# Attention logits rebuilt as paired half-height matmuls, with the PSUM layout, eviction and top-k head order changed to match

A Trainium2 kernel in raw Bass, reviewed for correctness before it was run.

## The reference

~~~python
import numpy as np
import jax
import jax.numpy as jnp
def _softmax(x, axis=-1):
    return jax.nn.softmax(x, axis=axis)
def _gelu(x):
    return jax.nn.gelu(x, approximate=True)
def _silu(x):
    return jax.nn.silu(x)
def _sigmoid(x):
    return jax.nn.sigmoid(x)
def _layernorm(x, axis=-1, eps=1e-05):
    m = jnp.mean(x, axis=axis, keepdims=True)
    v = jnp.var(x, axis=axis, keepdims=True)
    return (x - m) / jnp.sqrt(v + eps)
def _scatter_add(tgt, idx, src, axis=0):
    return tgt.at[idx].add(src)
def _segment_sum(src, seg, n):
    return jax.ops.segment_sum(src, seg, n)
kernel_name = 'mk_sandwich_d1_jaxref_r4_b2c2d7'
def setup_inputs(seed: int=0):
    np.random.seed(seed)
    _w = jnp.asarray
    def _L0_attn_setup():
        import jax, jax.numpy as jnp
        import numpy as np
        import math
        B, T, D = (4, 1024, 512)
        H = 16
        HD = D // H
        L = 64
        K_TOP = 4
        key = jax.random.key(seed)
        ks = jax.random.split(key, 10)
        lim = 1.0 / math.sqrt(D)
        u = lambda k, shape: jax.random.uniform(k, shape, jnp.float32, -lim, lim)
        return {'hidden_states': jax.random.normal(ks[0], (B, T, D), jnp.float32), 'Wq': u(ks[1], (D, D)), 'bq': u(ks[2], (D,)), 'Wk': u(ks[3], (D, D)), 'bk': u(ks[4], (D,)), 'Wv': u(ks[5], (D, D)), 'bv': u(ks[6], (D,)), 'Wo': u(ks[7], (D, D)), 'bo': u(ks[8], (D,)), 'latent_keys': jax.random.normal(ks[9], (L, D), jnp.float32) * 0.1}
    _L0_attn_in = _L0_attn_setup()
    def _L0_ffn_setup():
        import jax, jax.numpy as jnp
        import numpy as np
        D_MODEL = 512
        D_EXPERT = 2048
        EPS = 1e-08
        def ternary_quant(w):
            scale = jnp.mean(jnp.abs(w)) + EPS
            q = jnp.clip(jnp.round(w / scale), -1.0, 1.0) * scale
            return w + jax.lax.stop_gradient(q - w)
        key = jax.random.key(seed)
        k_x, k_up, k_gate, k_down = jax.random.split(key, 4)
        std_in = 1.0 / np.sqrt(D_MODEL)
        std_exp = 1.0 / np.sqrt(D_EXPERT)
        return {'x': jax.random.normal(k_x, (4, 512, D_MODEL), dtype=jnp.float32), 'W_up': jax.random.normal(k_up, (D_EXPERT, D_MODEL), dtype=jnp.float32) * std_in, 'W_gate': jax.random.normal(k_gate, (D_EXPERT, D_MODEL), dtype=jnp.float32) * std_in, 'W_down': jax.random.normal(k_down, (D_MODEL, D_EXPERT), dtype=jnp.float32) * std_exp}
    _L0_ffn_in = _L0_ffn_setup()
    _d = {'L0_attn_hidden_states': _L0_attn_in['hidden_states'], 'L0_attn_Wq': _L0_attn_in['Wq'], 'L0_attn_bq': _L0_attn_in['bq'], 'L0_attn_Wk': _L0_attn_in['Wk'], 'L0_attn_bk': _L0_attn_in['bk'], 'L0_attn_Wv': _L0_attn_in['Wv'], 'L0_attn_bv': _L0_attn_in['bv'], 'L0_attn_Wo': _L0_attn_in['Wo'], 'L0_attn_bo': _L0_attn_in['bo'], 'L0_attn_latent_keys': _L0_attn_in['latent_keys'], 'L0_ffn_W_up': _L0_ffn_in['W_up'], 'L0_ffn_W_gate': _L0_ffn_in['W_gate'], 'L0_ffn_W_down': _L0_ffn_in['W_down']}
    _x0 = _d['L0_attn_hidden_states']
    _d['L0_attn_hidden_states'] = jax.random.normal(jax.random.fold_in(jax.random.key(seed), 1), (2, 2048, 512), dtype=_x0.dtype)
    del _x0
    return _d
def reference(L0_attn_hidden_states, L0_attn_Wq, L0_attn_bq, L0_attn_Wk, L0_attn_bk, L0_attn_Wv, L0_attn_bv, L0_attn_Wo, L0_attn_bo, L0_attn_latent_keys, L0_ffn_W_up, L0_ffn_W_gate, L0_ffn_W_down):
    def _L0_attn_ref(hidden_states, Wq, bq, Wk, bk, Wv, bv, Wo, bo, latent_keys):
        import jax, jax.numpy as jnp
        import numpy as np
        import math
        B, T, D = (4, 1024, 512)
        H = 16
        HD = D // H
        L = 64
        K_TOP = 4
        b, t, d = hidden_states.shape
        Q = (hidden_states @ Wq.T + bq).reshape(b, t, H, HD).transpose(0, 2, 1, 3)
        K = (hidden_states @ Wk.T + bk).reshape(b, t, H, HD).transpose(0, 2, 1, 3)
        V = (hidden_states @ Wv.T + bv).reshape(b, t, H, HD).transpose(0, 2, 1, 3)
        latent = latent_keys.reshape(L, H, HD)
        attn_logits = jnp.einsum('bhtd,lhd->bhtl', Q, latent) / math.sqrt(HD)
        topk_logits, topk_idx = jax.lax.top_k(attn_logits, K_TOP)
        attn_weights = jax.nn.softmax(topk_logits, axis=-1)
        latent_h = latent.transpose(1, 0, 2)
        selected = latent_h[jnp.arange(H)[None, :, None, None], topk_idx]
        weighted = jnp.einsum('bhtk,bhtkd->bhtd', attn_weights, selected)
        attn_output = (weighted + V).transpose(0, 2, 1, 3).reshape(b, t, d)
        return attn_output @ Wo.T + bo
    def _L0_ffn_ref(x, W_up, W_gate, W_down):
        import jax, jax.numpy as jnp
        import numpy as np
        D_MODEL = 512
        D_EXPERT = 2048
        EPS = 1e-08
        def ternary_quant(w):
            scale = jnp.mean(jnp.abs(w)) + EPS
            q = jnp.clip(jnp.round(w / scale), -1.0, 1.0) * scale
            return w + jax.lax.stop_gradient(q - w)
        wu = ternary_quant(W_up)
        wg = ternary_quant(W_gate)
        wd = ternary_quant(W_down)
        up = jnp.einsum('bsd,ed->bse', x, wu)
        gate = jnp.einsum('bsd,ed->bse', x, wg)
        hidden = jax.nn.silu(up) * gate
        return jnp.einsum('bse,de->bsd', hidden, wd)
    x = L0_attn_hidden_states
    x = x + _layernorm(_L0_attn_ref(_layernorm(x, axis=-1), L0_attn_Wq, L0_attn_bq, L0_attn_Wk, L0_attn_bk, L0_attn_Wv, L0_attn_bv, L0_attn_Wo, L0_attn_bo, L0_attn_latent_keys), axis=-1)
    x = x + _layernorm(_L0_ffn_ref(_layernorm(x, axis=-1), L0_ffn_W_up, L0_ffn_W_gate, L0_ffn_W_down), axis=-1)
    return x
_drawn_inputs = setup_inputs
def setup_inputs(seed=0):
    import zlib
    import numpy as np
    out = dict(_drawn_inputs(seed))
    spreads = {}
    factors = {'L0_attn_bq': 3.303}
    for name, (base, spread) in spreads.items():
        noise = np.random.default_rng([zlib.crc32(name.encode()), seed]).standard_normal(out[name].shape)
        drawn = base * np.exp(spread * noise) if base else spread * noise
        out[name] = jnp.asarray(drawn.astype(out[name].dtype))
    for name, factor in factors.items():
        out[name] = (out[name] * factor).astype(out[name].dtype)
    return out
~~~

## The kernel before

This version passed the check below.

Parts that the change does not touch are left out, as marked.

~~~python
from contextlib import ExitStack
import concourse.bass as bass
from concourse import mybir
ALU = mybir.AluOpType
ACT = mybir.ActivationFunctionType
AX = mybir.AxisListType
F32 = mybir.dt.float32
F16 = mybir.dt.float16
U32 = mybir.dt.uint32
RMAX = bass.bass_isa.ReduceOp.max
RADD = bass.bass_isa.ReduceOp.add
P = 128
D = 512
KD = D // P
H = 16
HD = D // H
NL = 64
TOPK = 4
E = 2048
NE = E // P
TT = 4
CH = TT * P
PADS = 8 - TOPK
LW = NL + PADS
EPS = 1e-5
QEPS = 1e-8
PAD = -3.0e38
HIT = -1.0e30
XS = 2.0 ** 11
WS = 2.0 ** 13
AS = 2.0 ** 5
PROJ = AS / (XS * WS)
PS = 2.0 ** 11
HS = 2.0 ** -26
TINY = 2.0 ** -100
LOGITS = (0, 2, 1, 3, 4, 5, 6, 7)
def pe_order(kind):
    att, ffn = kind != "tail", kind != "first"
    o = []
    if kind == "first":
        o += [("WT", 0, n) for n in range(KD)]
    if att:
        o += [("Q", 0, m) for m in range(KD)]
        o += [("L", 0, n) for n in LOGITS[:4]]
        if kind == "first":
            o += [("WT", 0, n) for n in range(KD, 3 * KD)]
        o += [("L", 0, n) for n in LOGITS[4:]]
    if ffn:
        o += [("DN", -1, 0), ("DN", -1, 1)]
    if att:
        o += [("VW", 0, m) for m in range(KD)]
    if kind == "last":
        return o + [("WO", 0, t) for t in range(TT)] + [("DN", -1, 2), ("DN", -1, 3)]
    if ffn:
        o += [("DN", -1, 2)]
    if att:
        o += [("WO", 0, 0), ("WO", 0, 1), ("WO", 0, 2)]
    if ffn:
        o += [("DN", -1, 3)]
    if att:
        o += [("WO", 0, 3)]
    return o
def ring_plan(kind):
    if kind == "first":
        seq = pe_order(kind)
        shift = -len(seq) % 4
        return {job: ((n + shift) % 4, seq[n - 4] if n >= 4 else None) for n, job in enumerate(seq)}
    if kind == "tail":
        before = [(w, c - 1, n) for w, c, n in pe_order("last")[-4:]]
    else:
        before = [("WO", -1, 1), ("WO", -1, 2), ("WO", -1, 3), ("WO", -1, 3)]
    seq = before + pe_order(kind)
    return {seq[n]: (n % 4, seq[n - 4]) for n in range(4, len(seq))}
def build(nc, x, Wq, bq, Wv, bv, Wo, bo, lat, Wu, Wg, Wd, out):
    NCH = x.shape[0] * x.shape[1] // CH
    with ExitStack() as ctx:
        def sb(name, shape, dt=F32):
            return ctx.enter_context(nc.sbuf_tensor(name, shape, dt))
        def sem(name):
            return ctx.enter_context(nc.semaphore(name))
        TU = sb("TU", [P, KD * E], F16)
        TG = sb("TG", [P, KD * E], F16)
        TD = sb("TD", [P, NE * D], F16)
# ... lines 84 to 86 left out
        wT = [[sb(f"w{w}_{s}", [P, KD, D], F16) for s in ("hi", "lo")] for w in ("q", "v", "o")]
        latL = [sb(f"latL_{s}", [P, KD, 4 * NL], F16) for s in ("hi", "lo")]
        latV = [sb(f"latV_{s}", [P, H // 2, 2 * HD], F16) for s in ("hi", "lo")]
        bo_b = sb("bo_b", [P, D])
# ... lines 91 to 94 left out
        XT = sb("XT", [P, 2, KD, CH], F16)
        qaT = [sb(f"qaT_{s}", [P, KD, CH], F16) for s in ("hi", "lo")]
        Lb = sb("Lb", [P, 2, H, LW])
        Lr = sb("Lr", [P, H, LW])
        PT = sb("PT", [P, 2, 8, CH], F16)
# ... lines 100 to 153 left out
        ug = ctx.enter_context(nc.psum_tensor("ug", [P, 4, CH], F32))
        ring = ctx.enter_context(nc.psum_tensor("ring", [P, 4, CH], F32))
        PER = {}
# ... lines 157 to 199 left out
        FREED = {"Q": (q32_ready, KD), "L": (l_ready, 8),
# ... lines 201 to 220 left out
        ASUM_DVE = (0, 1, 2, 3)
        AHEAD = 3
        BELOW_DVE = (0, 1, 2, 3, 8, 16, 17, 18, 19, 20, 21, 22, 23)
        BELOW_ACT = (5, 7, 9, 11, 13, 15)
# ... lines 225 to 252 left out
        WSCALE = (0, 2, 3)
        block = ctx.enter_context(nc.Block())
        @block.sync
        def _(sp):
# ... lines 257 to 265 left out
            for s in range(2):
                sp.dma_start(latr[NL * s:NL * s + NL, :], lat).then_inc(aw_loaded[3], 16)
            sp.dma_start(bqc[:, :], bq.rearrange("(m p) -> p m", p=P), allow_slow_non_contiguous=True).then_inc(aw_loaded[4], 16)
            load_ffn(0, Wu, 0, 1, 2, 3)
# ... lines 270 to 278 left out
            def body(i, kind, att, ffn, nxt):
# ... lines 280 to 337 left out
                if kind == "last":
                    for t in range(TT):
                        t2(0, t)
                if ffn and nxt:
                    reload(2)
                if ffn:
                    out(2)
                if nxt:
                    t2(0, 0)
                    t2(0, 1)
                if ffn and nxt:
                    reload(3)
                if ffn:
# ... lines 351 to 355 left out
        def _(pe):
            def body(i, kind, att, ffn, nxt):
                plan = plans[kind]
                j = i - 1
                def bank_of(what, c, n):
                    bank, before = plan[(what, c, n)]
                    if before:
                        pk, pc, pn = before
                        s, per = FREED[pk]
                        if pk == "L":
                            pn = LOGITS.index(pn)
                        wait(pe, s, i + pc, per, pn + 1)
                    return bank
                def weights(w):
                    pe.wait_ge(aw_loaded[w], 16)
                    for m in range(KD):
                        bank = bank_of("WT", 0, KD * w + m)
                        for k in range(KD):
                            last = pe.transpose(ring[:, bank, k * P:(k + 1) * P],
                                                raw_a[w][:, m * D + k * P:m * D + (k + 1) * P], id32[:, :])
                        last.then_inc(wt_done, 1)
                def latents():
                    pe.wait_ge(aw_loaded[3], 32)
                    for g in range(KD):
                        last = pe.transpose(ug[:, 0, g * NL:(g + 1) * NL], latr[0:NL, g * P:(g + 1) * P],
                                            id32[0:NL, 0:NL])
                    last.then_inc(lat_done, 1)
                def ternary(n):
                    if n == 0:
                        pe.wait_ge(idents, 2)
                        pe.wait_ge(lat_lo, 1)
                    pe.wait_ge(tern_ready, n + 1)
                    if n >= 2:
                        pe.wait_ge(tp_evicted, n - 1)
                    for b in range(8):
                        o = ((b % 4) * 2 + b // 4) if n < 16 else b
                        last = pe.transpose(tpb[n % 2][:, o * P:(o + 1) * P], tern[n][:, b * P:(b + 1) * P], id16[:, :])
                    last.then_inc(tp_done, 1)
                def project(w, bank, m, stop):
                    n = 0
                    for k in range(KD):
                        for a, b in ((0, 0), (0, 1), (1, 0)):
                            n += 1
                            last = pe.matmul(ring[:, bank, :], wT[w][a][:, k, m * P:(m + 1) * P], XT[:, b, k, :],
                                             start=(n == 1), stop=(stop and n == 3 * KD), skip_group_check=not stop)
                    return last
                def q(m):
                    bank = bank_of("Q", 0, m)
                    if m == 0:
                        for s in range(2):
                            wait(pe, x_t[s], i, 32, 32)
                        if kind == "first":
                            pe.wait_ge(wt_lo, KD)
                    project(0, bank, m, True).then_inc(q_done, 1)
                def logits(*tiles):
                    for b, t in [(b, t) for b in range(2) for t in tiles]:
                        bank = bank_of("L", 0, 2 * t + b)
                        if t == 0:
                            wait(pe, q_lo, i, KD - 1, b + 2)
                            if b:
                                wait(pe, q_lo3, i, 1, 1)
                            if kind == "first" and b == 0:
                                pe.wait_ge(lat_lo, 1)
                        for g in (2 * b, 2 * b + 1):
                            for n, (a, c) in enumerate(((0, 0), (0, 1), (1, 0))):
                                last = pe.matmul(ring[:, bank, (g % 2) * 256:(g % 2) * 256 + 256],
                                                 qaT[a][:, g, t * P:(t + 1) * P], latL[c][:, g, :],
                                                 start=(n == 0), stop=(n == 2))
                        last.then_inc(l_done, 1)
                def vw(m):
                    bank = bank_of("VW", 0, m)
                    if m == 0 and kind == "first":
                        pe.wait_ge(wt_lo, 3 * KD)
                    project(1, bank, m, False)
                    if m == 0:
                        wait(pe, p_t, i, 16 * TT, 16 * TT)
                        if kind == "first":
                            pe.wait_ge(lat_lo, 2)
                    for n, (a, c) in enumerate(((0, 0), (0, 1), (1, 0))):
                        for s in range(2):
                            last = pe.matmul(ring[64 * s:64 * s + 64, bank, :], latV[a][:, 2 * m + s, :],
                                             PT[:, c, 2 * m + s, :], start=False, stop=(n == 2), skip_group_check=True)
                    last.then_inc(vw_done, 1)
                def wo(t):
                    bank = bank_of("WO", 0, t)
                    n = 0
                    for k in range(KD):
                        if t == 0:
                            wait(pe, a_lo, i, KD, k + 1)
                        for a, b in ((0, 0), (0, 1), (1, 0)):
                            n += 1
                            last = pe.matmul(ring[:, bank, :], qaT[a][:, k, t * P:(t + 1) * P], wT[2][b][:, k, :],
                                             start=(n == 1), stop=(n == 3 * KD))
                    last.then_inc(wo_done, 1)
                def upgate(e):
                    if e == 0:
                        for s in range(2):
                            wait(pe, x1_t[s], j, 32, 32)
                    wait(pe, h32_ready, j, NE, e - 1)
                    for s, w in ((0, tu), (1, tg)):
                        for k in range(KD):
                            for b in range(2):
                                last = pe.matmul(ug[:, 2 * (e % 2) + s, :], w[:, k, e * P:(e + 1) * P], X1T[:, b, k, :],
                                                 start=(k == 0 and b == 0), stop=(k == KD - 1 and b == 1))
                    last.then_inc(ug_done, 1)
                def down(t):
                    bank = bank_of("DN", -1, t)
                    for e in range(NE):
                        if t == 0:
                            wait(pe, h_lo, j, NE, e + 1)
                        for a in range(2):
                            last = pe.matmul(ring[:, bank, :], hT[:, a, e, t * P:(t + 1) * P], td[:, e, :],
                                             start=(e == 0 and a == 0), stop=(e == NE - 1 and a == 1))
                    last.then_inc(dn_done, 1)
                if kind == "first":
                    pe.wait_ge(idents, 1)
                    weights(0)
                    latents()
                if att:
                    for m in range(KD):
                        q(m)
                if kind == "first":
                    ternary(0)
                    ternary(1)
                if att:
                    logits(0, 1)
                if kind == "first":
                    weights(1)
                    after = {3: [(weights, 2)], 5: [(logits, 2)], 8: [(logits, 3)], 15: [(vw, 0)],
# ... lines 485 to 492 left out
                for e in range(NE):
                    upgate(e)
                    if att and e == 5:
                        logits(2)
                    if att and e == 9:
                        logits(3)
                down(0)
# ... lines 500 to 516 left out
        def _(act):
            def body(i, kind, att, ffn, nxt):
# ... lines 519 to 522 left out
                def s1_rows(c, t):
# ... lines 524 to 537 left out
                    elif t < 2:
                        wait(act, p_t, i + c, 16 * TT, 0)
                    else:
                        wait(act, x_t[t % 2], i + c, 32, 16)
                    act.activation(half[:, 0:D], rows, ACT.Copy).then_inc(x_hi, 1)
                def t2_rows(c, t):
                    wait(act, ln2_bias, i + c, TT, t + 1)
                    if t:
                        wait(act, x1_lo, i + c, TT, t)
                    elif nxt:
                        wait(act, x_lo, i + 1, TT, TT)
                    else:
                        wait(act, x1_lo, i - 1, TT, TT)
                    act.activation(xn[:, :], residual(kind == "last" and c == 0)[:, t, :], ACT.Identity, scale=rsx[:, t % 2:t % 2 + 1],
                                   bias=nbx[:, t % 2:t % 2 + 1]).then_inc(xn2_ready, 1)
                    wait(act, xn2_ready, i + c, TT, t + 1)
                    if t >= 2:
                        wait(act, x1_t[t % 2], i + c, 32, 16)
                    elif kind == "mid":
                        wait(act, x_t[t % 2], i + 1, 32, 32)
                    else:
                        wait(act, p_t, i, 16 * TT, 16 * TT)
                    act.activation(halves[:, t % 2, 0:D], xn[:, :], ACT.Copy).then_inc(x1_hi, 1)
                def weights_hi(w):
                    if w < 2:
                        act.wait_ge(scales, w + 1)
                    for m in range(KD):
                        act.wait_ge(wt_done, KD * w + m + 1)
                        act.activation(wT[w][0][:, :, m * P:(m + 1) * P], blocks("WT", 0, KD * w + m), ACT.Copy,
                                       scale=up[:, WSCALE[w]:WSCALE[w] + 1]).then_inc(wt_hi, 1)
                def latL_hi():
                    act.wait_ge(lat_done, 1)
                    act.wait_ge(zeroed, 1)
                    for hh in range(4):
                        rows = slice(HD * hh, HD * hh + HD)
                        last = act.activation(latL[0][rows, :, hh * NL:(hh + 1) * NL],
                                              ug[rows, 0, 0:KD * NL].rearrange("p (g l) -> p g l", g=KD), ACT.Copy,
                                              scale=up[rows, 1:2])
                    last.then_inc(lat_hi, 1)
                def latV_hi():
                    for hh in range(2):
                        rows = slice(NL * hh, NL * hh + NL)
                        last = act.activation(latV[0][rows, :, hh * HD:(hh + 1) * HD],
                                              latr[rows, :].rearrange("p (j h d) -> p j h d", h=2, d=HD)[:, :, hh, :],
                                              ACT.Copy, scale=up[rows, 2:3])
                    last.then_inc(lat_hi, 1)
                def abs_sum(*pieces):
                    for n in pieces:
                        act.wait_ge(w_loaded[n], 16)
                        before = n - len(ASUM_DVE)
                        if before:
                            act.wait_ge(asum_done, before)
                        act.activation(junk, stages[n // 8][n % 8], ACT.Abs, accum_out=asum[:, n:n + 1]).then_inc(asum_done, 1)
                def sign(n):
                    w, q = n // 8, n % 8
                    act.wait_ge(tern_scale, w + 1)
                    slot_free(act, n)
                    act.activation(tern[n], stages[w][q], ACT.Sign, bias=hw[:, w:w + 1]).then_inc(sign_ready, 1)
                def evict_ternary(n):
                    act.wait_ge(tp_done, n + 1)
                    w, q = n // 8, n % 8
                    if w < 2:
                        dst = (tu, tg)[w][:, :, 256 * q:256 * q + 256]
                        src = tpb[n % 2].rearrange("p (k e) -> p k e", k=KD)
                    else:
                        dst = td[:, 8 * (q % 2):8 * (q % 2) + 8, (q // 2) * P:(q // 2 + 1) * P]
                        src = tpb[n % 2].rearrange("p (j d) -> p j d", j=8)
                    act.activation(dst, src, ACT.Copy).then_inc(tp_evicted, 1)
                def q(m):
                    wait(act, q_done, i, KD, m + 1)
                    if m < 2:
                        wait(act, a_lo, i - 1, KD, m + 3)
                    else:
                        wait(act, q_lo, i, KD - 1, m - 1)
                    act.activation(p32[:, m % 2, :], ring[:, plan[("Q", 0, m)][0], :], ACT.Identity,
                                   scale=PROJ, bias=bqs[:, m:m + 1]).then_inc(q32_ready, 1)
                    wait(act, q32_ready, i, KD, m + 1)
                    wait(act, wo_done, i, TT, 0)
                    act.activation(qaT[0][:, m, :], p32[:, m % 2, :], ACT.Copy).then_inc(q_hi, 1)
                def logits(*tiles):
                    for b, t in [(b, t) for b in range(2) for t in tiles]:
                        wait(act, l_done, i, 8, LOGITS.index(2 * t + b) + 1)
                        if b == 0:
                            wait(act, p_ready, i, TT, t - 1)
                        act.activation(Lb[:, t % 2, 8 * b:8 * b + 8, 0:NL],
                                       ring[:, plan[("L", 0, 2 * t + b)][0], :].rearrange("p (h l) -> p h l", h=8),
                                       ACT.Copy, scale=clo[:, 0:1]).then_inc(l_ready, 1)
                def exp4(t):
                    wait(act, d4_ready, i, TT, t + 1)
                    act.activation(d4[:, t % 2, :, :], d4[:, t % 2, :, :], ACT.Exp).then_inc(e4_ready, 1)
                def exps(t):
                    wait(act, shifted, i, TT, t + 1)
                    act.activation(Lb[:, t % 2, :, 0:NL], Lb[:, t % 2, :, 0:NL], ACT.Exp).then_inc(e_ready, 1)
                def probs_hi(t):
                    wait(act, p_ready, i, TT, t + 1)
                    if t:
                        wait(act, p_t, i, 16 * TT, 16 * t)
                    for s in range(2):
                        if t == 0 and ffn:
                            wait(act, x1_t[s], i - 1, 32, 32)
                    act.activation(halves[:, 0, :], Pb, ACT.Copy, scale=PS).then_inc(p_hi, 1)
                def vw(m):
                    wait(act, vw_done, i, KD, m + 1)
                    if m == 0:
                        wait(act, q_lo, i, KD - 1, KD - 1)
                    elif m == 1:
                        wait(act, q_lo3, i, 1, 1)
                    else:
                        wait(act, a_lo, i, KD, m - 1)
                    act.activation(p32[:, m % 2, :], ring[:, plan[("VW", 0, m)][0], :], ACT.Identity,
                                   scale=PROJ, bias=bvs[:, m:m + 1]).then_inc(a32_ready, 1)
                    wait(act, a32_ready, i, KD, m + 1)
                    wait(act, l_done, i, 8, 8)
                    act.activation(qaT[0][:, m, :], p32[:, m % 2, :], ACT.Copy).then_inc(a_hi, 1)
                def tanh(e):
                    wait(act, ug_done, j, NE, e + 1)
                    wait(act, h32_ready, j, NE, e - 1)
                    act.activation(ugt[:, e % 2, :], ug[:, 2 * (e % 2), :], ACT.Tanh, scale=cu[:, 0:1]).then_inc(tanh_ready, 1)
                def hidden_hi(e):
                    wait(act, h32_ready, j, NE, e + 1)
                    if e == 0:
                        wait(act, dn_done, j, TT, 0)
                    act.activation(hT[:, 0, e, :], ugt[:, 2 + e % 2, :], ACT.Copy).then_inc(h_hi, 1)
                def out_rows(t):
                    wait(act, f_sum, j, TT, t + 1)
                    act.activation(out_buf[t % 2], out_buf[t % 2], ACT.Identity, bias=nbf[:, t % 2:t % 2 + 1]).then_inc(out_ready, 1)
                if kind == "first":
                    for t in range(TT):
                        s1_rows(0, t)
# ... lines 667 to 669 left out
                if att:
                    for m in range(KD):
                        q(m)
                        if ffn and m == 0:
                            t2_rows(-1, 2)
                        if ffn and m == 1:
                            t2_rows(-1, 3)
                if att:
                    logits(0, 1)
                if kind == "first":
                    evict_ternary(0)
                    evict_ternary(1)
# ... lines 682 to 745 left out
        def _(pool):
# ... lines 747 to 751 left out
            for s in range(2):
                pool.memset(latV[s][:, :, :], 0.0)
                pool.memset(latL[s][:, :, :], 0.0)
            pool.memset(Lb[:, :, :, NL:LW], PAD).then_inc(zeroed, 1)
            pool.wait_ge(consts, 1)
            def rstd(dst, src, width, var_ready, c, per, n, done):
# ... lines 758 to 776 left out
            def body(i, kind, att, ffn, nxt):
                j = i - 1
                def low_q(m):
                    wait(pool, q_hi, i, KD, m + 1)
                    pool.tensor_tensor(qaT[1][:, m, :], p32[:, m % 2, :], qaT[0][:, m, :], ALU.subtract).then_inc(q_lo, 1)
                def low_a(m):
                    wait(pool, a_hi, i, KD, m + 1)
                    pool.tensor_tensor(qaT[1][:, m, :], p32[:, m % 2, :], qaT[0][:, m, :], ALU.subtract).then_inc(a_lo, 1)
                def shift(t):
                    wait(pool, replaced, i, TT, t + 1)
                    buf = Lb[:, t % 2, :, 0:NL]
                    pool.tensor_tensor(buf, buf, v8[:, t % 2, :, 0:1].broadcast_to([P, H, NL]), ALU.subtract).then_inc(shifted, 1)
                def normalise(t):
                    wait(pool, recip_ready, i, TT, t + 1)
                    wait(pool, p_raw, i, TT, t + 1)
                    wait(pool, p_lo, i, TT, t)
                    pool.tensor_tensor(Pb.rearrange("p (h l) -> p h l", h=H), Lb[:, t % 2, :, 0:NL],
                                       r4[:, t % 2, :].rearrange("p (h a) -> p h a", a=1).broadcast_to([P, H, NL]),
                                       ALU.mult).then_inc(p_ready, 1)
                def hidden_lo(e):
                    wait(pool, h_hi, j, NE, e + 1)
# ... lines 798 to 863 left out
        def _(dve):
# ... lines 865 to 867 left out
            def powers(g):
# ... lines 869 to 876 left out
                dve.reciprocal(inv[:, cols], sc[:, cols]).then_inc(sc_step, 1)
                dve.tensor_tensor(clo[:, one], sc[:, 2 * g:2 * g + 1], sc[:, 2 * g + 1:2 * g + 2], ALU.mult).then_inc(sc_step, 1)
                dve.wait_ge(sc_step, at + 4)
                dve.tensor_scalar(up[:, cols], inv[:, cols], WS, None, ALU.mult)
                dve.tensor_scalar(upb[:, one], inv[:, 2 * g:2 * g + 1], AS, None, ALU.mult).then_inc(sc_step, 1)
                dve.tensor_scalar(clo[:, one], clo[:, one], (float(HD) ** -0.5, 1.0)[g] / (AS * WS), None, ALU.mult).then_inc(sc_step, 1)
                dve.wait_ge(sc_step, at + 6)
                dve.tensor_scalar((bqs, bvs)[g][:, :], (bqc, bvc)[g][:, :], upb[:, one], None, ALU.mult).then_inc(scales, 1)
# ... lines 885 to 898 left out
            def ternarise(n):
                w, q = n // 8, n % 8
                if n in BELOW_DVE:
                    slot_free(dve, n)
                    dve.tensor_scalar(tern[n], stages[w][q], nhw[:, w:w + 1], None, ALU.is_lt).then_inc(own_below, 1)
                    dve.wait_ge(own_below, BELOW_DVE.index(n) + 1)
                elif n in BELOW_ACT:
                    dve.wait_ge(sign_ready, BELOW_ACT.index(n) + 1)
                else:
                    dve.wait_ge(below_ready, n + 1 - sum(m < n for m in BELOW_DVE + BELOW_ACT))
                dve.scalar_tensor_tensor(out=tern[n], in0=stages[w][q], scalar=hw[:, w:w + 1], in1=tern[n],
                                         op0=ALU.is_gt, op1=ALU.min if n in BELOW_ACT else ALU.subtract).then_inc(tern_ready, 1)
            def ffn_scales():
                dve.tensor_scalar(cu[:, :], sw[:, 0:1], 0.5 / XS, None, ALU.mult)
# ... lines 913 to 917 left out
            def body(i, kind, att, ffn, nxt):
                plan = plans[kind]
                j = i - 1
                def blocks(what, c, n):
                    return ring[:, plan[(what, c, n)][0], :].rearrange("p (k b) -> p k b", k=KD)
                def ln1_stat(c):
                    wait(dve, x_in_loaded, i + c, 16, 16)
# ... lines 925 to 938 left out
                def s1_lo(c, t):
                    wait(dve, x_hi, i + c, TT, t + 1)
                    rows, half = split_buffers(kind, c, t)
                    dve.tensor_tensor(half[:, D:2 * D], rows, half[:, 0:D], ALU.subtract).then_inc(x_lo, 1)
                def weights_lo(w):
                    for m in range(KD):
# ... lines 945 to 949 left out
                def low_q():
                    wait(dve, q_hi, i, KD, KD)
                    dve.tensor_tensor(qaT[1][:, 3, :], p32[:, 1, :], qaT[0][:, 3, :], ALU.subtract).then_inc(q_lo3, 1)
                def latL_lo():
                    dve.wait_ge(lat_hi, 1)
                    for hh in range(4):
                        rows = slice(HD * hh, HD * hh + HD)
                        last = dve.scalar_tensor_tensor(out=latL[1][rows, :, hh * NL:(hh + 1) * NL],
                                                        in0=ug[rows, 0, 0:KD * NL].rearrange("p (g l) -> p g l", g=KD),
                                                        scalar=up[rows, 1:2], in1=latL[0][rows, :, hh * NL:(hh + 1) * NL],
                                                        op0=ALU.mult, op1=ALU.subtract)
                    last.then_inc(lat_lo, 1)
                def latV_lo():
                    dve.wait_ge(lat_hi, 2)
                    for hh in range(2):
                        rows = slice(NL * hh, NL * hh + NL)
                        last = dve.scalar_tensor_tensor(out=latV[1][rows, :, hh * HD:(hh + 1) * HD],
                                                        in0=latr[rows, :].rearrange("p (j h d) -> p j h d", h=2, d=HD)[:, :, hh, :],
                                                        scalar=up[rows, 2:3], in1=latV[0][rows, :, hh * HD:(hh + 1) * HD],
                                                        op0=ALU.mult, op1=ALU.subtract)
                    last.then_inc(lat_lo, 1)
                def t2_lo(c, t):
                    wait(dve, x1_hi, i + c, TT, t + 1)
                    dve.tensor_tensor(halves[:, t % 2, D:2 * D], xn[:, :], halves[:, t % 2, 0:D], ALU.subtract).then_inc(x1_lo, 1)
                def hidden(e):
                    wait(dve, tanh_ready, j, NE, e + 1)
                    dve.scalar_tensor_tensor(out=ugt[:, e % 2, :], in0=ugt[:, e % 2, :], scalar=1.0,
                                             in1=ug[:, 2 * (e % 2), :], op0=ALU.add, op1=ALU.mult).then_inc(t1_ready, 1)
                    wait(dve, t1_ready, j, NE, e + 1)
                    wait(dve, h_lo, j, NE, e - 1)
                    dve.scalar_tensor_tensor(out=ugt[:, 2 + e % 2, :], in0=ugt[:, e % 2, :], scalar=HS,
                                             in1=ug[:, 2 * (e % 2) + 1, :], op0=ALU.mult, op1=ALU.mult).then_inc(h32_ready, 1)
                def maxes(t, b):
                    wait(dve, l_ready, i, 8, LOGITS.index(2 * t + b) + 1)
                    if b == 0:
                        wait(dve, shifted, i, TT, t - 1)
                    dve.sem_inc(own_wait, 1)
                    for h in range(8 * b, 8 * b + 8):
                        last = dve.max(v8[:, t % 2, h, :], Lb[:, t % 2, h, 0:NL])
                    if b:
                        last.then_inc(top8, 1)
                def slots(t):
                    wait(dve, top8, i, TT, t + 1)
                    dve.memset(v8[:, t % 2, :, TOPK:8], PAD).then_inc(v8_ready, 1)
                    wait(dve, recip_ready, i, TT, t - 1)
                    dve.tensor_tensor(d4[:, t % 2, :, :], v8[:, t % 2, :, 0:TOPK],
                                      v8[:, t % 2, :, 0:1].broadcast_to([P, H, TOPK]), ALU.subtract).then_inc(d4_ready, 1)
                def replace(t, b):
                    wait(dve, v8_ready, i, TT, t + 1)
                    wait(dve, p_raw, i, TT, t)
                    if ffn and t == 0 and b == 0:
                        for o in (2, 3):
                            wait(dve, out_stored[o], j, 16, 0)
                    dve.sem_inc(own_wait, 1)
                    for h in range(8 * b, 8 * b + 8):
                        last = dve.match_replace(Lr[:, h, :], v8[:, t % 2, h, :], Lb[:, t % 2, h, :], HIT)
                    if b:
                        last.then_inc(replaced, 1)
                def sums(t):
                    wait(dve, e4_ready, i, TT, t + 1)
                    dve.tensor_reduce(s4[:, t % 2, :], d4[:, t % 2, :, :], AX.X, ALU.add).then_inc(sum_ready, 1)
                    wait(dve, sum_ready, i, TT, t + 1)
                    wait(dve, p_ready, i, TT, t - 1)
                    dve.reciprocal(r4[:, t % 2, :], s4[:, t % 2, :]).then_inc(recip_ready, 1)
                def select(t):
                    wait(dve, e_ready, i, TT, t + 1)
                    buf = Lb[:, t % 2, :, 0:NL]
                    dve.scalar_tensor_tensor(out=buf, in0=Lr[:, :, 0:NL], scalar=HIT, in1=buf,
                                             op0=ALU.is_equal, op1=ALU.mult).then_inc(p_raw, 1)
                def probs_lo(t):
                    wait(dve, p_hi, i, TT, t + 1)
                    dve.scalar_tensor_tensor(out=halves[:, 1, :], in0=Pb, scalar=PS, in1=halves[:, 0, :],
                                             op0=ALU.mult, op1=ALU.subtract).then_inc(p_lo, 1)
                def f_a(t):
                    s = t % 2
                    wait(dve, dn_done, j, TT, t + 1)
                    dve.bn_stats(stf[:, s, :], ring[:, plan[("DN", -1, t)][0], :]).then_inc(f_stats, 1)
                    wait(dve, f_stats, j, TT, t + 1)
                    dve.sem_inc(own_wait, 1)
# ... lines 1029 to 1033 left out
                def f_b(t):
# ... lines 1035 to 1039 left out
                    dve.scalar_tensor_tensor(out=nbf[:, s:s + 1], in0=mvf[:, s, 0:1], scalar=rcf[:, s:s + 1],
                                             in1=(nby_last if kind == "tail" else nby)[:, t:t + 1],
                                             op0=ALU.mult, op1=ALU.subtract, reverse1=True).then_inc(f_bias, 1)
                    wait(dve, out_stored[(t + 2) % 4], j, 16, 16 if t >= 2 else 0)
                    dve.scalar_tensor_tensor(out=out_buf[s], in0=ring[:, plan[("DN", -1, t)][0], :], scalar=rcf[:, s:s + 1],
                                             in1=residual(kind == "tail")[:, t, :], op0=ALU.mult, op1=ALU.add).then_inc(f_sum, 1)
                def y_a(t):
                    s = t % 2
                    wait(dve, wo_done, i, TT, t + 1)
                    if kind == "first" and t == 0:
                        dve.wait_ge(aw_loaded[6], 16)
                        dve.wait_ge(lat_lo, 2)
                    wait(dve, x1_ready, i, TT, t - 1)
                    dve.scalar_tensor_tensor(out=row[:, s, :], in0=ring[:, plan[("WO", 0, t)][0], :], scalar=clo[:, 1:2],
                                             in1=bo_b[:, :], op0=ALU.mult, op1=ALU.add).then_inc(y_ready, 1)
                    wait(dve, y_ready, i, TT, t + 1)
# ... lines 1056 to 1061 left out
                def y_b(t):
                    s = t % 2
                    wait(dve, y_rstd, i, TT, t + 1)
                    if kind == "last":
                        wait(dve, xn1_ready, i, TT, TT)
                    else:
                        wait(dve, x_res_loaded[t], i, 16, 16)
                    buf = residual(kind == "last")[:, t, :]
# ... lines 1070 to 1144 left out
                AFTER = {0: [(maxes, 0, 0)], 1: [(maxes, 0, 1), (slots, 0), (replace, 0, 0)],
# ... lines 1146 to 1210 left out
_INS = ["L0_attn_hidden_states", "L0_attn_Wq", "L0_attn_bq", "L0_attn_Wv", "L0_attn_bv", "L0_attn_Wo", "L0_attn_bo",
        "L0_attn_latent_keys", "L0_ffn_W_up", "L0_ffn_W_gate", "L0_ffn_W_down"]
def kernel(**inputs):
# ... lines 1214 to 1219 left out
    for name in _INS:
        a = _np.ascontiguousarray(inputs[name])
        arrays[f"in_{name}"] = a
        args.append(nc.dram_tensor(f"in_{name}", a.shape, _mybir.dt.from_np(a.dtype), kind="ExternalInput").ap())
    shape = inputs["L0_attn_hidden_states"].shape
    o = nc.dram_tensor("out_dram", shape, _mybir.dt.float32, kind="ExternalOutput").ap()
# ... lines 1226 to 1229 left out
~~~

## The change

Each latent group is block diagonal, so a full-height logits matmul spends half of its columns on zero blocks. The change splits each group's contraction into two 64-row halves, which sit in different row tiles of the array and write different PSUM banks, so the two can run side by side. Bank (t, b) then holds heads 4g+2b+s for every g. ScalarE scatters them back to natural head order in `Lb`, and the max pass visits the same heads. Logits jobs become tile-major, so `LOGITS` is the identity order.

~~~diff
--- before.py
+++ after.py
@@ -32,9 +32,9 @@
 PROJ = AS / (XS * WS)
 PS = 2.0 ** 11
 HS = 2.0 ** -26
 TINY = 2.0 ** -100
-LOGITS = (0, 2, 1, 3, 4, 5, 6, 7)
+LOGITS = (0, 1, 2, 3, 4, 5, 6, 7)
 def pe_order(kind):
     att, ffn = kind != "tail", kind != "first"
     o = []
     if kind == "first":
@@ -407,22 +407,27 @@
                         if kind == "first":
                             pe.wait_ge(wt_lo, KD)
                     project(0, bank, m, True).then_inc(q_done, 1)
                 def logits(*tiles):
-                    for b, t in [(b, t) for b in range(2) for t in tiles]:
-                        bank = bank_of("L", 0, 2 * t + b)
-                        if t == 0:
-                            wait(pe, q_lo, i, KD - 1, b + 2)
-                            if b:
+                    banks = {(t, b): bank_of("L", 0, 2 * t + b) for t in tiles for b in range(2)}
+                    if kind == "first" and 0 in tiles:
+                        pe.wait_ge(lat_lo, 1)
+                    for g in range(KD):
+                        if 0 in tiles:
+                            if g < 3:
+                                wait(pe, q_lo, i, KD - 1, g + 1)
+                            else:
                                 wait(pe, q_lo3, i, 1, 1)
-                            if kind == "first" and b == 0:
-                                pe.wait_ge(lat_lo, 1)
-                        for g in (2 * b, 2 * b + 1):
+                        for t in tiles:
                             for n, (a, c) in enumerate(((0, 0), (0, 1), (1, 0))):
-                                last = pe.matmul(ring[:, bank, (g % 2) * 256:(g % 2) * 256 + 256],
-                                                 qaT[a][:, g, t * P:(t + 1) * P], latL[c][:, g, :],
-                                                 start=(n == 0), stop=(n == 2))
-                        last.then_inc(l_done, 1)
+                                for b in range(2):
+                                    rows = slice(64 * b, 64 * b + 64)
+                                    last = pe.matmul(ring[:, banks[t, b], g * 128:(g + 1) * 128],
+                                                     qaT[a][rows, g, t * P:(t + 1) * P],
+                                                     latL[c][rows, g, 128 * b:128 * b + 128],
+                                                     start=(n == 0), stop=(n == 2))
+                                    if g == KD - 1 and n == 2:
+                                        last.then_inc(l_done, 1)
                 def vw(m):
                     bank = bank_of("VW", 0, m)
                     if m == 0 and kind == "first":
                         pe.wait_ge(wt_lo, 3 * KD)
@@ -614,15 +619,16 @@
                     wait(act, q32_ready, i, KD, m + 1)
                     wait(act, wo_done, i, TT, 0)
                     act.activation(qaT[0][:, m, :], p32[:, m % 2, :], ACT.Copy).then_inc(q_hi, 1)
                 def logits(*tiles):
-                    for b, t in [(b, t) for b in range(2) for t in tiles]:
-                        wait(act, l_done, i, 8, LOGITS.index(2 * t + b) + 1)
-                        if b == 0:
-                            wait(act, p_ready, i, TT, t - 1)
-                        act.activation(Lb[:, t % 2, 8 * b:8 * b + 8, 0:NL],
-                                       ring[:, plan[("L", 0, 2 * t + b)][0], :].rearrange("p (h l) -> p h l", h=8),
-                                       ACT.Copy, scale=clo[:, 0:1]).then_inc(l_ready, 1)
+                    for t in tiles:
+                        for b in range(2):
+                            wait(act, l_done, i, 8, 2 * t + b + 1)
+                            if b == 0:
+                                wait(act, p_ready, i, TT, t - 1)
+                            act.activation(Lb[:, t % 2, :, :].rearrange("p (g b s) l -> p g b s l", b=2, s=2)[:, :, b, :, 0:NL],
+                                           ring[:, plan[("L", 0, 2 * t + b)][0], :].rearrange("p (g s l) -> p g s l", g=KD, s=2),
+                                           ACT.Copy, scale=clo[:, 0:1]).then_inc(l_ready, 1)
                 def exp4(t):
                     wait(act, d4_ready, i, TT, t + 1)
                     act.activation(d4[:, t % 2, :, :], d4[:, t % 2, :, :], ACT.Exp).then_inc(e4_ready, 1)
                 def exps(t):
@@ -983,9 +989,9 @@
                     wait(dve, l_ready, i, 8, LOGITS.index(2 * t + b) + 1)
                     if b == 0:
                         wait(dve, shifted, i, TT, t - 1)
                     dve.sem_inc(own_wait, 1)
-                    for h in range(8 * b, 8 * b + 8):
+                    for h in (4 * g + 2 * b + s for g in range(KD) for s in range(2)):
                         last = dve.max(v8[:, t % 2, h, :], Lb[:, t % 2, h, 0:NL])
                     if b:
                         last.then_inc(top8, 1)
                 def slots(t):
~~~

## The check

The check is the build for the chip, then a run in the instruction-level simulator with its race detector on. The run must end, and the outputs must be finite and agree with the reference within bounds. The ways it can end:

A. it passes
B. a data race: two accesses to the same memory (SBUF, PSUM or DRAM) that nothing orders, a PSUM bank conflict among them
C. a semaphore race: a wait that different increments can meet, or an increment or clear that is not ordered with a wait and can change what the wait sees
D. deadlock or hang: instructions wait on each other for ever, whether the build finds the cycle, the simulator stops, or the run times out
E. NaN or inf turns up in an output or on the way
F. wrong values: finite, but they differ from the reference by more than the check allows
G. a read of memory that was never written or still holds another tile's data, or an access out of bounds
H. the build refuses the kernel: no space, an operand or instruction that the hardware rules do not allow, or a check of the builder such as low-precision accumulation
I. the chip stops the program with an error

## The review, before the run

**Matmul operands.** `latL` holds head hh of a group in rows 32hh..32hh+31 and columns 64hh..64hh+63; the Pool memset zeroes the rest. Rows 64b..64b+63 therefore touch only columns 128b..128b+127, which is exactly the slice taken. Both operands start at partition 0 or 64 with K=64, and the output is [128,128]. Dropping the other half removes only products with zero, so the numerics are unchanged.

**PSUM banks.** `banks[t, 0]` and `banks[t, 1]` are neighbours in the ring plan, hence distinct. Row tile 0 writes only b=0 banks and row tile 64 only b=1 banks. The PSUM page of the Trainium skill forbids two row tiles in one bank and quadrant at once; that never occurs here.

**Written bits.** `start=(n == 0)` clears the whole bank. In one bank the order is g=0 n=0..2, then g=1, and so on, so each group is closed before the next start. The groups open together lie in different banks.

**Counts.** `l_done` fires at g=3, n=2 for each (t, b), which is 8 per chunk in order 2t+b. ACT waits for `2 * t + b + 1`. `l_ready` follows the same order, and `maxes` and `bank_of` use `LOGITS.index`, now the identity. Matmuls complete in program order, so the b=1 increment cannot stand in for b=0.

**Bank reuse.** All banks of a call are now awaited up front. For tiles 0 and 1 these are the four Q banks, through `q32_ready`. In the middle chunks L4..L7 follow L0..L3, giving `l_ready` 1..4, all from ACT's `logits(0, 1)`. In the first chunk L4..L7 follow the last four WT jobs. ACT runs all four `q(m)` before any logits eviction, so no new cycle goes through ACT.

**qaT.** Group g waits for `q_lo` ≥ g+1 for g<3 and `q_lo3` for g=3, which covers the hi and lo halves. Overwriting by `vw` still waits for `l_done` 8, whose last increment follows every logits matmul.

**New dependency, worth most doubt.** L(0,0) now needs g=3, hence DVE's `low_q`; before, it needed only groups 0 and 1. A DVE stream that ran `maxes(0, 0)` before `low_q` would hang. In middle and last chunks PE issues `upgate(0)` after `logits(0, 1)`, which already required `q_lo3`. So `low_q` must precede `hidden(0)`, and `AFTER[0]` places `maxes(0, 0)` behind it. The first chunk's DVE schedule is not shown. There ACT evicts logits only after the last `q`, so `low_q` has its inputs before any max can start, and an early place is natural.

**Lb layout.** `"p (g b s) l -> p g b s l"` at b gives [P,4,2,64], matching the source `(g s l)`; columns g·128+s·64 land at head 4g+2b+s. `maxes` enumerates the same eight heads. `replace` keeps natural order, but it waits on `v8_ready`, which follows both max passes, so both evictions are covered.

**Interleaved footprints.** ACT may write b=1 heads while DVE reads b=0 heads between them. The bytes are disjoint, but bounding ranges overlap, which would matter only to a coarse detector. The existing `weights_hi` writes have the same interleaved shape, `[:, :, m * P:(m + 1) * P]`, and `weights_lo` appears to follow them piece by piece.

**Buffer reuse in Lb.** The `p_ready` wait with t-1 stands before the b=0 write of each tile, and the b=1 write follows on the same engine.

The least trusted place is the `q_lo3` dependency in the first chunk's DVE order.

A 82%, B 5%, C 2%, D 5%, E 0.5%, F 2.5%, G 1%, H 1.5%, I 0.5%.

Forecast: A

## The result

The version passed the check. It also gave the right result on a Trainium2 chip.

## Which parts matter

Each of these was run through the same check:

- the change without its part at lines 36 to 36 (from `LOGITS = (0, 2, 1, 3, 4, 5, 6, 7)`) of the kernel before: failed with a data race ("PsumBankConflict: PSUM bank conflict (core 0): PE WRITE(ring) and the earlier Activation READ(ring) both use PSUM bank 5, partitions 0-31, and nothing orders them: the earlier instruction is Activation instruction #31 and engine PE is only synchronized with Activation instructions through #30. Two engines may not access one 2048-byte PSUM bank within the same 32-partition quadrant at the same time, reads included and whether or not their bytes overlap (here partitions 0-127 on Activation and 0-127 on PE): the bank is one single-ported RAM per partition a")
- the change without its part at lines 618 to 624 (from `for b, t in [(b, t) for b in range(2) for t in tiles]:`) of the kernel before: failed with a data race ("PsumBankConflict: PSUM bank conflict (core 0): PE WRITE(ring) and the earlier Activation READ(ring) both use PSUM bank 5, partitions 0-31, and nothing orders them: the earlier instruction is Activation instruction #31 and engine PE is only synchronized with Activation instructions through #30. Two engines may not access one 2048-byte PSUM bank within the same 32-partition quadrant at the same time, reads included and whether or not their bytes overlap (here partitions 0-127 on Activation and 0-127 on PE): the bank is one single-ported RAM per partition a")

## Why

**Three places must use one order.** The `first` ring plan gives job n of `pe_order` the bank `(n + shift) % 4` (the other plans amount to `n % 4`), and the next user of that bank waits through `bank_of`. For an L job the count is `pn = LOGITS.index(pn)` plus one, on `l_ready`. So the position of a job in `LOGITS` must equal the position of its eviction on ScalarE. In the new version `LOGITS` is the identity, and ScalarE evicts with `for t in tiles:` outside `for b in range(2):`, which is 0, 1, 2, 3. PE's last matmuls raise `l_done` in the same order.

**What the two partial runs show.** The `first` plan has 4+4+4+8+4+4+4 = 32 jobs, so the shift is 0. The first four L jobs are n = 8..11 on ring banks 0..3. The next jobs are WT 4..7, issued by `weights(1)`.

- With the old `LOGITS` kept, ring bank 1 belongs to L2. WT 5 (n = 13) takes that bank after waiting for `l_ready` 2. ScalarE's second eviction is L1, from bank 2; L2 is evicted third.
- With the old ScalarE loop kept, ring bank 1 belongs to L1. ScalarE evicts 0, 2, 1, 3, so `l_ready` 2 stands for L2 and L1 is read third.

In both, the ring wait before PE's transposes into ring bank 1 covers the first two evictions, while the third reads that bank. The tool reports the conflict on PSUM bank 5, with PE synchronised through #30 and the reader being #31. Ring bank 1 is PSUM bank 5 if `ug`, allocated first, takes banks 0..3. The consecutive ids fit counts two and three, though the message names no job. The old ScalarE loop would also have put columns in the wrong heads of `Lb`; that run stopped at the conflict, so the values were not seen.

**Operands and accumulation.** `latL_hi` fills rows 32hh with columns 64hh and Pool zeroes the rest. Rows 64b..64b+63 therefore need only `128 * b:128 * b + 128`. Within one bank g is the outer loop, so each `start=(n == 0)` comes after the previous column group has stopped. Interleaving two g in one bank would let one start clear the other's written bits (not run).

**Row tiles.** The two halves write `banks[t, b]` for different b. The Trainium skill's page "PSUM — Partial Sum Buffer" says two row tiles of the array must not write one bank and quadrant at once. Putting both halves in one bank could break this (not run).

**qaT.** In the call that holds tile 0, each g waits for `q_lo` at g+1, or for `q_lo3`, before its first matmul. The overwrite by `vw` waits for `l_done` 8, whose last increment is on the last logits matmul of the chunk.

**Lb.** Bank (t, b) lands on heads 4g+2b+s, and `maxes` visits exactly those. With the old head range, `maxes(t, 0)` would read heads 2, 3, 6 and 7 after waiting for the b=0 eviction but not for the b=1 one (not run). `replace` keeps the natural order because `v8_ready` follows `top8`, hence both evictions.

**Not settled.** No run removes the `q_lo3` wait, the new `maxes` order or the PE loop alone. The position of DVE's `low_q` in the first chunk is not printed; the runs of the whole version show that it does not hang. Nothing shows whether the row tiles overlapped in time or what speed was gained.

## On a chip

A simulator pass alone leaves open how the two row tiles really overlap in the array and whether their writes to PSUM collide; the skill's PSUM page describes such collisions as measured hardware errors. Here the version also gave the right result on a Trainium2 chip, so no wrong values from a collision showed in that run; it shows neither how the tiles overlapped nor any timing.

## The review in hindsight

The forecast was right. The deciding step was the count check: `l_done` "8 per chunk in order 2t+b", with `l_ready` following "the same order" and `bank_of` using "`LOGITS.index`, now the identity". Both partial runs break exactly that agreement and fail.

The review stated it in one paragraph and did not work out which bank a mismatch would expose. Doing so from `pe_order("first")` gives WT 5 against the third eviction. That would have shown the one-line `LOGITS` edit and the ScalarE loop edit as a pair that must move together.

It placed least trust in the `q_lo3` dependency of the first chunk, whose DVE order is left out above. That was a fair doubt, and the pass closes it for this version, but no run probes it separately. The remarks on row tiles, on closed accumulation groups and on the head scatter agree with the printed code and with the result.

## What to carry to other kernels

When jobs share a ring of PSUM banks and a bank is released by a counter, the count used in the wait must reach the eviction of the job that last held the bank; in this kernel that means one permutation for bank order, evictions and wait. After any reordering, write out job, bank, wait value and eviction position for one turn of the ring; one swapped pair is enough for a bank conflict, as both partial runs show. When a contraction is split over row tiles, check that tiles which may run together write different PSUM banks.
